# A change to a kernel

A Trainium2 kernel in raw Bass. Each change is traced through the code before it is run; then its result is given, and at the end why.

## The inputs

From the reference program:

~~~python
kernel_name = 'mk_adaln_d2_jaxref_r4_0d3cc5'
~~~

The reference program's inputs, by name, type and shape:

~~~text
L0_attn_x: float32 [2, 2048, 256]
L0_attn_Wqkv: float32 [256, 768]
L0_attn_Wg: float32 [256, 256]
L0_attn_bg: float32 [256]
L0_attn_Wp: float32 [256, 256]
L0_attn_bp: float32 [256]
L0_ffn_router_w: float32 [8, 256]
L0_ffn_w1: float32 [8, 256, 1024]
L0_ffn_b1: float32 [8, 1024]
L0_ffn_w2: float32 [8, 1024, 256]
L0_ffn_b2: float32 [8, 256]
L0_c: float32 [2, 256]
L0_wmod: float32 [256, 1536]
L1_attn_W1q: float32 [256, 256]
L1_attn_b1q: float32 [256]
L1_attn_W2q: float32 [256, 256]
L1_attn_b2q: float32 [256]
L1_attn_W1k: float32 [256, 256]
L1_attn_b1k: float32 [256]
L1_attn_W2k: float32 [256, 256]
L1_attn_b2k: float32 [256]
L1_attn_W1v: float32 [256, 256]
L1_attn_b1v: float32 [256]
L1_attn_W2v: float32 [256, 256]
L1_attn_b2v: float32 [256]
L1_attn_ln_w: float32 [256]
L1_attn_ln_b: float32 [256]
L1_ffn_centroids: float32 [8, 256]
L1_ffn_gamma: float32 [8, 256]
L1_ffn_beta: float32 [8, 256]
L1_ffn_W1: float32 [8, 1024, 256]
L1_ffn_b1: float32 [8, 1024]
L1_ffn_W2: float32 [8, 256, 1024]
L1_ffn_b2: float32 [8, 256]
L1_c: float32 [2, 256]
L1_wmod: float32 [256, 1536]
~~~

## The kernel

This version passes the check below. Parts that the changes do not touch are left out, as marked.

~~~python
import numpy as np
import concourse.bass as bass
from concourse import mybir
from contextlib import ExitStack
NAMES = [
    'L0_attn_x', 'L0_attn_Wqkv', 'L0_attn_Wg', 'L0_attn_bg', 'L0_attn_Wp', 'L0_attn_bp', 'L0_ffn_router_w',
    'L0_ffn_w1', 'L0_ffn_b1', 'L0_ffn_w2', 'L0_ffn_b2', 'L0_c', 'L0_wmod', 'L1_attn_W1q', 'L1_attn_b1q',
    'L1_attn_W2q', 'L1_attn_b2q', 'L1_attn_W1k', 'L1_attn_b1k', 'L1_attn_W2k', 'L1_attn_b2k', 'L1_attn_W1v',
    'L1_attn_b1v', 'L1_attn_W2v', 'L1_attn_b2v', 'L1_attn_ln_w', 'L1_attn_ln_b', 'L1_ffn_centroids',
    'L1_ffn_gamma', 'L1_ffn_beta', 'L1_ffn_W1', 'L1_ffn_b1', 'L1_ffn_W2', 'L1_ffn_b2', 'L1_c', 'L1_wmod']
def program(nc, d, out):
    f32, bf16, f32r = mybir.dt.float32, mybir.dt.bfloat16, mybir.dt.float32r
    i32, u32 = mybir.dt.int32, mybir.dt.uint32
    ALU, ACT, AX = mybir.AluOpType, mybir.ActivationFunctionType, mybir.AxisListType
    P = 128
    B, N, C = 2, 2048, 256
    T = B * N // P
    TB = T // B
    GT = 4
    G = T // GT
    GB = G // B
    GN = GT * P
    K = C // P
    H, D = 16, 16
    HC = P // D
    E, F = 8, 1024
    M = F // P
    CAP = N * 2 // E + 1
    RB = 114
    NB0 = B * CAP // RB
    JB = 3
    RN = JB * RB
    assert NB0 * RB == B * CAP
    NB1 = T + E - 1
    EPS = 1e-5
    ctx = ExitStack()
    with ctx:
        def sb(name, shape, dt=f32, on=ctx):
            return on.enter_context(nc.sbuf_tensor(name, shape, dt))
        def sem(name):
            return ctx.enter_context(nc.semaphore(name))
        norm_dram = nc.dram_tensor("norm_dram", [B * N, C], f32).ap()
        feat_dram = nc.dram_tensor("feat_dram", [B * N, C], f32).ap()
        acc_dram = nc.dram_tensor("acc_dram", [B * N, C], f32).ap()
        l1f = ExitStack()
        o_b2 = sb("o_b2", [P, E, C], on=l1f)
        l1r = ExitStack()
        best = sb("best", [P, T], on=l1r)
        alpha = sb("alpha", [P, T], on=l1r)
        alpha_rest = sb("alpha_rest", [P, T], on=l1r)
        top_rank = sb("top_rank", [P, T], on=l1r)
        tie = sb("tie", [P, T, E], on=l1r)
        hot = sb("hot", [P, T, E], on=l1r)
        in_tile = sb("in_tile", [P, E, T], on=l1r)
        upto = sb("upto", [P, E, T], on=l1r)
        place = sb("place", [P, T, E], on=l1r)
        place_of = sb("place_of", [P, T], on=l1r)
        row_of, block_of = sb("row_of", [P, T], on=l1r), sb("block_of", [P, T], on=l1r)
        restart = sb("restart", [P, E, T], on=l1r)
        n_blocks, blocks_upto, blocks_before = sb("n_blocks", [P, E], on=l1r), sb("blocks_upto", [P, E], on=l1r), sb("blocks_before", [P, E], on=l1r)
        beyond = sb("beyond", [P, NB1, E], on=l1r)
        below = sb("below", [P, P], on=l1r)
        weight_e = sb("weight_e", [P, E], on=l1r)
        iota_row, iota_block = sb("iota_row", [P, P], on=l1r), sb("iota_block", [P, NB1], on=l1r)
        NP1, CT = 6, 8
        pay1 = sb("pay1", [P, T, NP1], bf16, on=l1r)
        hot_row = sb("hot_row", [P, 2, CT, P], bf16, on=l1r)
        hot_block = sb("hot_block", [P, 2, CT, NB1], bf16, on=l1r)
        hot_pay1 = sb("hot_pay1", [P, 2, CT, NB1, NP1], bf16, on=l1r)
        packed1 = sb("packed1", [P, NB1, NP1], on=l1r)
        slot_free = sb("slot_free", [P, NB1], on=l1r)
        slot_alpha = sb("slot_alpha", [P, NB1], on=l1r)
        l1r.close()
        o_in = sb("o_in", [P, 2, C], on=l1f)
        oT1 = sb("oT1", [P, 2, K, P], on=l1f)
        o_mid = sb("o_mid", [P, F], on=l1f)
        o_midT = sb("o_midT", [P, M, P], on=l1f)
        o_b1 = sb("o_b1", [P, 2, M], on=l1f)
        o_y = sb("o_y", [P, C], on=l1f)
        o_part = sb("o_part", [P, B, C], on=l1f)
        o_out = sb("o_out", [P, 2, C], on=l1f)
        l1f.close()
        X = sb("X", [P, T, C])
        ident = sb("ident", [P, P])
# ... lines 85 to 95 left out
        gate_bias = sb("gate_bias", [P, K])
        slot_from, slot_to = sb("slot_from", [P, NB1], u32), sb("slot_to", [P, NB1], u32)
        slot_gate1 = sb("slot_gate1", [P, B, NB1])
        expert_of = sb("expert_of", [P, NB1], i32)
        gamma_col, beta_col = sb("gamma_col", [P, K, E]), sb("beta_col", [P, K, E])
        b1_cols = sb("b1_cols", [P, E, M])
        l0 = ExitStack()
        wmod = sb("wmod", [P, 2, K, 6 * C], on=l0)
        mag = sb("mag", [P, B, 2, C], on=l0)
# ... lines 105 to 132 left out
        lsum = sb("lsum", [P, 2, GT], on=l0)
        l0.close()
        l0f = ExitStack()
        w_raw = sb("w_raw", [P, 2, K * F], on=l0f)
        w_hi = sb("w_hi", [P, 2, 2, K * F], f32r, on=l0f)
# ... lines 138 to 145 left out
        low_half = sb("low_half", [P, 2], on=l0f)
        l0s = ExitStack()
        probT = sb("probT", [P, B, P], on=l0s)
        above = sb("above", [P, B, P], on=l0s)
# ... lines 150 to 176 left out
        packed = sb("packed", [P, E, NB0, NP0], on=l0s)
        l0s.close()
        picked = sb("picked", [P, 2, JB, C], on=l0f)
        pT = sb("pT", [P, K, RN], on=l0f)
# ... lines 181 to 184 left out
        y_out = sb("y_out", [P, 2, JB, C], on=l0f)
        l0f.close()
        e_w1 = sb("e_w1", [P, E, K, F])
        l1a = ExitStack()
        a_w1 = sb("a_w1", [P, 3, K, C], on=l1a)
        a_w2 = sb("a_w2", [P, 3, K, C], on=l1a)
# ... lines 191 to 206 left out
        a_out = sb("a_out", [P, GT, C], on=l1a)
        feat = sb("feat", [P, GT, C], on=l1a)
        feat_n = sb("feat_n", [P, GT, C], on=l1a)
        feat_gb, featT = a_out, aT
        l1a.close()
        e_w2 = sb("e_w2", [P, E, M, C])
        bank = [ctx.enter_context(nc.psum_tensor(f"bank{i}", [P, 512], f32)) for i in range(8)]
        x_loaded = [sem(f"x_loaded{n}") for n in range(4)]
        c_loaded, mod_loaded = sem("c_loaded"), [sem(f"mod_loaded{n}") for n in range(3)]
        w_loaded, wp_loaded, w_scaled = sem("w_loaded"), sem("wp_loaded"), sem("w_scaled")
        const_made = sem("const_made")
        c_ready, c_wide_ready = sem("c_ready"), sem("c_wide_ready")
        modp_ready, mod_step = sem("modp_ready"), sem("mod_step")
        rowp_ready, row_copied, row_step = sem("rowp_ready"), sem("row_copied"), sem("row_step")
        stats_made, mv_made, ve_made, rstd_made = sem("stats_made"), sem("mv_made"), sem("ve_made"), sem("rstd_made")
        xn_made, xT_ready, hT_made = sem("xn_made"), sem("xT_ready"), sem("hT_made")
# ... lines 223 to 252 left out
        fT_ready, fT_made, rl_ready, logit_made = sem("fT_ready"), sem("fT_made"), sem("rl_ready"), sem("logit_made")
        feat_stored, base_stored = sem("feat_stored"), sem("base_stored")
        ew2_in, o_in_ready, l1_small = sem("ew2_in"), sem("o_in_ready"), sem("l1_small")
        s_const, s_step, best_tanh, count_ready = sem("s_const"), sem("s_step"), sem("best_tanh"), sem("count_ready")
        row_hot, block_hot, pay_hot, pack_ready = sem("row_hot"), sem("block_hot"), sem("pay_hot"), sem("pack_ready")
        o_gathered, o_scattered = [sem(f"o_gathered{u}") for u in range(2)], [sem(f"o_scattered{u}") for u in range(2)]
# ... lines 259 to 272 left out
        PARTS = ((0, 1), (1, 2), (2, GB), (GB, G))
        def wait(eng, s, v):
            if not isinstance(v, int) or v > 0:
                eng.wait_ge(s, v)
        def steps(eng, step):
            step(0)
            step(1)
            with eng.Fori(0, 2) as i:
                for u in range(2):
                    step(2 * i + 2 + u, u)
            for g in range(6, G + 1):
                step(g)
        def norms(g):
            at = isinstance(g, int)
            if at and g == 0:
                return None, NL0 + 2, None, NL0 + 3
            if at and g > G - 3:
                n = NL0 + 4 * (G - 2) + 3 * (g - (G - 2))
                return n, None, n + 1, n + 2
            n = NL0 + 4 * g
            return n, n + 1, n + 2, n + 3
        def norms_before(g):
            return norms(g - 1) if isinstance(g, int) else tuple(n - 4 for n in norms(g))
        @block.sync
        def _(sp):
# ... lines 298 to 301 left out
            def load_x(n):
                g0, g1 = PARTS[n]
                sp.dma_start(X[:, g0 * GT:g1 * GT], xv[:, g0 * GT:g1 * GT]).then_inc(x_loaded[n], 16)
# ... lines 305 to 332 left out
            def load_expert(e):
                sp.dma_start(w_raw[:, 0].rearrange("p (k f) -> p k f", k=K), w1_v[:, bass.ds(e, 1)].rearrange("p e k f -> p (e k) f")).then_inc(w_in, 16)
                sp.dma_start(w_raw[:, 1].rearrange("p (m c) -> p m c", m=M), w2_v[:, bass.ds(e, 1)].rearrange("p e m c -> p (e m) c")).then_inc(w_in, 16)
# ... lines 336 to 353 left out
            def store_step(g, u=None):
                if isinstance(g, int) and g == 0:
                    return
                sp.wait_ge(xn_made, GT * (norms(g)[2] + 1))
                sp.dma_start(feat_v[:, bass.ds((g - 1) * GT, GT)], feat_n[:]).then_inc(feat_stored, 16)
                sp.wait_ge(fg_step, 2 * g)
                sp.dma_start(out_v[:, bass.ds((g - 1) * GT, GT)], X[:, bass.ds((g - 1) * GT, GT)]).then_inc(base_stored, 16)
            steps(sp, store_step)
            sp.wait_ge(feat_stored, 16 * G)
            sp.wait_ge(base_stored, 16 * G)
            sp.dma_start(gamma_col[:], d['gamma']).then_inc(l1_small, 16)
            sp.dma_start(beta_col[:], d['beta']).then_inc(l1_small, 16)
# ... lines 366 to 371 left out
            for u in range(2):
                sp.wait_ge(o_scattered[u], 16 * ((NB1 + 1 - u) // 2))
        ROWS_AT = (1, 2)
        SLOT_STATS, SLOT_APPLY, SLOT_TURN, SLOT_LOGITS, SLOT_SOFTMAX = 6, 7, 8, 9, 10
        SLOTS = SLOT_SOFTMAX + GT * (GB - 1) + 2
        def first_pair(i):
            return isinstance(i, int) and i == 0
        def pT_count(e, r):
            return 14 * e + (4, 10, 14)[r]
        def blocks1(eng, block):
            for n in range(2):
                block(n, n, 0)
            with eng.Fori(1, (NB1 - 3) // 2) as i:
                for u in range(2):
                    block(2 * i + u, u, i)
            for n in range(NB1 - 3, NB1):
                block(n, n % 2, n // 2)
        def l1_row(b, a):
            src = l_row[:, :, a] if a < 2 else row[:, 1, :, (2, 1, 3)[a - 2]]
            return src[:, bass.ds(b, 1)]
        def reciprocal_root(pool, n):
            pool.wait_ge(ve_made, n)
            nc.gpsimd.tensor_tensor(rstd[:], var_eps[:], half[:], ALU.pow).then_inc(rstd_made, 1)
        @block.gpsimd
        def _(pool):
# ... lines 397 to 457 left out
            def gather(q):
                if q >= 2:
                    pool.wait_ge(turned, q - 1)
                for j in range(JB):
                    blk = q * JB + j
                    nc.gpsimd.indirect_dma_start(out=picked[0:RB, q % 2, j], out_offset=None, in_=norm_dram,
                                                 in_offset=bass.IndirectOffsetOnAxis(ap=slot_tok[0:RB, blk // NB0, blk % NB0:blk % NB0 + 1], axis=0)
                                                 ).then_inc(gathered[q % 2], 16)
            def scatter(q):
                if q % JB == 0 and q:
                    for u in range(2):
                        pool.wait_ge(scattered[u], 16 * JB * ((q + 1 - u) // 2))
                for j in range(JB):
                    blk = q * JB + j
                    pool.wait_ge(f_made, blk + 1)
                    nc.gpsimd.indirect_dma_start(out=acc_dram, out_offset=bass.IndirectOffsetOnAxis(ap=slot_tok[0:RB, blk // NB0, blk % NB0:blk % NB0 + 1], axis=0),
                                                 in_=y_out[0:RB, q % 2, j], in_offset=None, compute_op=ALU.add).then_inc(scattered[q % 2], 16)
            def hidden_rest(q):
                for m in range(M):
                    pool.wait_ge(hid_hi_made, M * q + m + 1)
                    nc.gpsimd.tensor_tensor(hid_lo[:, m], hid[:, m % 4], hid_hi[:, m].bitcast(f32), ALU.subtract).then_inc(hid_lo_made, 1)
            gather(0)
            gather(1)
# ... lines 481 to 497 left out
            def all_tiles(ap):
                return ap.to_broadcast([P, GT, C])
            def x_of(g):
                return X[:, bass.ds(g * GT, GT)]
            def add_ln_bias(g, n, b):
                pool.wait_ge(xn_made, GT * (n + 1))
                nc.gpsimd.tensor_tensor(x_of(g), x_of(g), all_tiles(l1_row(b, 1)), ALU.add).then_inc(lnb_added, 1)
# ... lines 505 to 519 left out
                    nc.gpsimd.tensor_tensor(x_of(h), x_of(h), feat_gb[:], ALU.add).then_inc(fg_step, 1)
                if n_next is not None:
                    add_ln_bias(g + 2, n_next, (g + 2) // GB)
                if not (isinstance(g, int) and g == G):
                    reciprocal_root(pool, n_out + 1)
            steps(pool, pool_step)
            pool.wait_ge(base_stored, 16 * G)
            imp = dict(channel_multiplier=0, allow_small_or_imprecise_dtypes=True)
            nc.gpsimd.iota(weight_e[:], [[-1, E]], base=E, **imp).then_inc(s_const, 1)
            nc.gpsimd.memset(below[:], 1.0).then_inc(s_const, 1)
            nc.gpsimd.memset(restart[:], 1.0).then_inc(s_const, 1)
            nc.gpsimd.iota(iota_row[:], [[1, P]], base=0, **imp).then_inc(s_const, 1)
            nc.gpsimd.iota(iota_block[:], [[1, NB1]], base=0, **imp).then_inc(s_const, 1)
            nc.gpsimd.iota(pay1[:, :, 0], [[0, T]], base=0, channel_multiplier=1, allow_small_or_imprecise_dtypes=True).then_inc(s_const, 1)
            nc.gpsimd.iota(pay1[:, :, 1], [[1, T]], base=0, **imp).then_inc(s_const, 1)
            nc.gpsimd.memset(pay1[:, :, 5], 1.0).then_inc(s_const, 1)
            pool.wait_ge(s_const, 8)
            nc.gpsimd.affine_select(out=below[:], in_=below[:], compare_op=ALU.is_ge, fill=0.0, base=-1,
                                    pattern=[[1, P]], channel_multiplier=-1).then_inc(s_const, 1)
            nc.gpsimd.memset(restart[:, :, 0:1], 0.0).then_inc(s_const, 1)
            pool.wait_ge(s_const, 10)
            pool.wait_ge(s_step, 28)
            with pool.Fori(0, T // CT // 2) as i:
                for u in range(2):
                    c = 2 * i + u
                    pool.wait_ge(block_hot, c + 1)
                    pool.wait_ge(pack_ready, c + 1)
                    nc.gpsimd.tensor_tensor(hot_pay1[:, u], hot_block[:, u].rearrange("p t (h o) -> p t h o", o=1).to_broadcast([P, CT, NB1, NP1]),
                                            pay1[:, bass.ds(c * CT, CT)].rearrange("p t (o n) -> p t o n", o=1).to_broadcast([P, CT, NB1, NP1]),
                                            ALU.mult).then_inc(pay_hot, 1)
            pool.wait_ge(feat_stored, 16 * G)
            pool.wait_ge(s_step, 36)
            def gather1(n):
                if n >= 2:
                    pool.wait_ge(o_turned, n - 1)
                nc.gpsimd.indirect_dma_start(out=o_in[:, n % 2], out_offset=None, in_=feat_dram,
                                             in_offset=bass.IndirectOffsetOnAxis(ap=slot_from[:, n:n + 1], axis=0)).then_inc(o_gathered[n % 2], 16)
            def scatter1(n):
                pool.wait_ge(o_made1, n + 1)
                nc.gpsimd.indirect_dma_start(out=out, out_offset=bass.IndirectOffsetOnAxis(ap=slot_to[:, n:n + 1], axis=0), in_=o_out[:, n % 2],
                                             in_offset=None, bounds_check=B * N - 1, oob_is_err=False, compute_op=ALU.add).then_inc(o_scattered[n % 2], 16)
            for n in range(NB1 + 3):
                if n < NB1:
                    gather1(n)
                if n >= 3:
                    scatter1(n - 3)
        @block.scalar
        def _(act):
            act.wait_ge(c_loaded, 32)
            nc.scalar.activation(c_act[:], c_sb[:], ACT.Silu).then_inc(c_ready, 1)
            def copy_rows(l, b):
                for h in range(2):
                    act.wait_ge(rowp_ready, 2 * (B * l + b) + h + 1)
                    nc.scalar.activation(row[:, l, b, 2 * h:2 * h + 2], bank[h][:].rearrange("p (a c) -> p a c", a=2), ACT.Copy).then_inc(row_copied, 1)
            def modulate(g, l, w, n, u):
                for k in range(K):
                    act.wait_ge(xT_ready, K * n + k + 1)
                    nc.scalar.activation(hT[:, u, k], bank[k][:], ACT.Identity, scale=mod_col[:, l, w + 1, k, g:g + 1],
                                         bias=mod_col[:, l, w, k, g:g + 1]).then_inc(hT_made, 1)
            act.wait_ge(mod_step, 2)
            def turned_k(g, c):
                act.wait_ge(kt_ready, K * g + c + 1)
                nc.scalar.activation(k_tok[:, c], bank[6][:].rearrange("p (a c) -> p a c", a=GT), ACT.Copy).then_inc(kt_made, 1)
# ... lines 583 to 614 left out
            def round_weights(e, v):
                act.wait_ge(w_in, 32 * (e + 1))
                for a in range(2):
                    for h in range(2):
                        part = slice(h * F, (h + 1) * F)
                        nc.scalar.activation(w_hi[:, v, a, part], w_raw[:, a, part], ACT.Copy).then_inc(w_hi_made, 1)
# ... lines 621 to 639 left out
            def mid_and_k(g, s):
                for a in range(3):
                    for m in range(K):
                        n = 2 * a + m
                        act.wait_ge(mid_ready, 6 * g + n + 1)
                        nc.scalar.activation(midT[:, a, m], bank[2 + n % 2][:], ACT.Gelu, bias=a_bias[:, a, m:m + 1]).then_inc(mid_made, 1)
                for m in range(K):
                    act.wait_ge(k2_ready, K * g + m + 1)
                    nc.scalar.activation(akT[:, s, m], bank[m][:], ACT.Identity, bias=a_bias[:, 4, m:m + 1]).then_inc(k2_made, 1)
                for c in range(K):
                    act.wait_ge(kk_ready, K * g + c + 1)
                    nc.scalar.activation(ak_tok[:, s, c], bank[2 + c][:].rearrange("p (a c) -> p a c", a=GT), ACT.Copy).then_inc(kk_made, 1)
            mid_and_k(0, 0)
            def act_step(g, u=None):
                u = g % 2 if u is None else u
                if not (isinstance(g, int) and g >= G - 1):
                    mid_and_k(g + 1, 1 - u)
                if not (isinstance(g, int) and g == 0):
                    for k in range(K):
                        act.wait_ge(fT_ready, K * (g - 1) + k + 1)
                        nc.scalar.activation(featT[:, k], bank[k][:], ACT.Copy).then_inc(fT_made, 1)
            steps(act, act_step)
            act.wait_ge(s_step, 1)
            nc.scalar.activation(alpha[:], best[:], ACT.Tanh, scale=0.5).then_inc(best_tanh, 1)
            def act_block(n, u, pair):
                act.wait_ge(o_b1_made, n + 1)
                for m in range(M):
                    if m % 4 == 0:
                        act.wait_ge(o_midT_ready, 2 * n + 1 + m // 4)
                    nc.scalar.activation(o_midT[:, m], bank[3 + m // 4][:, (m % 4) * P:(m % 4 + 1) * P], ACT.Relu,
                                         bias=o_b1[:, u, m:m + 1]).then_inc(o_midT_made, 1)
            blocks1(act, act_block)
        @block.vector
        def _(dve):
            dve.wait_ge(c_ready, 1)
            nc.vector.tensor_copy(c_wide[:], c_act[:].rearrange("p l k (b o) -> p l k b o", o=1).to_broadcast([P, 2, K, B, P])).then_inc(c_wide_ready, 1)
            def copy_columns(l, w0, w1, n, src):
                dve.wait_ge(modp_ready, n + 1)
                to = mod_col[:, l, w0:w1]
                nc.vector.tensor_copy(to.rearrange("p w k b -> p (w k b)"), src[:, 0:(w1 - w0) * K * B]).then_inc(mod_step, 1)
                dve.wait_ge(mod_step, 2 * n + 1)
                scales = to.rearrange("p (s w) k b -> p s w (k b)", w=2)[:, :, 1]
                nc.vector.tensor_scalar(scales, scales, 1.0, None, ALU.add).then_inc(mod_step, 1)
                dve.wait_ge(mod_step, 2 * n + 2)
# ... lines 684 to 704 left out
            def tiles_of(g):
                return [X[:, bass.ds(g * GT + j, 1)].rearrange("p a c -> p (a c)") for j in range(GT)]
            def normalise(g, n, u, stored=None):
                layer_norm(tiles_of(g), [xn[:, u, j] for j in range(GT)], n, stored, u)
            def layer_norm(tile, to, n, stored=None, u=None, before=None):
                ln_stats(tile, n)
                ln_apply(tile, to, n, stored, u, before)
            def ln_stats(tile, n):
                nc.vector.memset(mean[:], 0.0).then_inc(stats_made, 1)
                for j in range(GT):
                    nc.vector.bn_stats(stat[:, j], tile[j]).then_inc(stats_made, 1)
                dve.wait_ge(stats_made, (GT + 1) * (n + 1))
                even, odd = [stat[:, :, 3 * a:3 * a + 3] for a in range(2)]
                nc.vector.tensor_tensor(mean_dif[:], even[:, :, 1], odd[:, :, 1], ALU.subtract).then_inc(mv_made, 1)
                nc.vector.tensor_tensor(mean[:], even[:, :, 1], odd[:, :, 1], ALU.add).then_inc(mv_made, 1)
                nc.vector.scalar_tensor_tensor(spread[:], even[:, :, 2], C * EPS, odd[:, :, 2], ALU.add, ALU.add).then_inc(mv_made, 1)
                dve.wait_ge(mv_made, 5 * n + 3)
                nc.vector.scalar_tensor_tensor(mean_dif[:], mean_dif[:], 0.25, mean_dif[:], ALU.mult, ALU.mult).then_inc(mv_made, 1)
                nc.vector.tensor_scalar(mean[:], mean[:], 0.5, None, ALU.mult).then_inc(mv_made, 1)
                dve.wait_ge(mv_made, 5 * n + 5)
                nc.vector.scalar_tensor_tensor(var_eps[:], spread[:], 1.0 / C, mean_dif[:], ALU.mult, ALU.add).then_inc(ve_made, 1)
            def ln_apply(tile, to, n, stored=None, u=None, before=None):
                if stored is not None:
                    dve.wait_ge(n_stored[u], 16 * stored)
                if before:
                    wait(dve, *before)
                dve.wait_ge(rstd_made, n + 1)
                for j in range(GT):
                    nc.vector.tensor_scalar(to[j], tile[j], mean[:, j:j + 1], rstd[:, j:j + 1],
                                            ALU.subtract, ALU.mult).then_inc(xn_made, 1)
                dve.wait_ge(xn_made, GT * (n + 1))
            n = 0
            for b in range(B):
# ... lines 738 to 776 left out
                for s in range(SLOTS):
# ... lines 778 to 803 left out
                    if i >= 0 and s % GT == SLOT_SOFTMAX % GT:
# ... lines 805 to 808 left out
                        nc.vector.tensor_tensor(lg[:, u], lp, lmax[:, u].rearrange("p (t o) -> p t o", o=1).to_broadcast([P, GT, E]),
                                                ALU.subtract).then_inc(lsub_made, 1)
                    if i >= 0 and s % GT == (SLOT_SOFTMAX + 1) % GT:
                        dve.wait_ge(lexp_made, g + 1)
# ... lines 813 to 824 left out
            ROUNDS, LOW = 15, 28
# ... lines 826 to 832 left out
            dve.wait_ge(pay_step, 1)
            nc.vector.tensor_tensor(gate_rest[:], prob[:], pay[:, :, :, 2], ALU.subtract).then_inc(pay_step, 1)
            dve.wait_ge(pay_step, 2)
            nc.vector.tensor_copy(pay[:, :, :, 3], gate_rest[:]).then_inc(pay_step, 1)
            dve.wait_ge(pay_step, 3)
            nc.vector.tensor_tensor(pay[:, :, :, 4], gate_rest[:], pay[:, :, :, 3], ALU.subtract).then_inc(pay_step, 1)
            dve.wait_ge(pt_ready, 1)
            nc.vector.tensor_copy(probT[:], bank[0][:, 0:B * P].rearrange("p (b t) -> p b t", b=B)).then_inc(pt_made, 1)
# ... lines 841 to 883 left out
            dve.wait_ge(r_step, 3)
            nc.vector.tensor_tensor(need[:], need[:], bank[1][:, B:2 * B], ALU.subtract).then_inc(r_step, 1)
            dve.wait_ge(r_step, 4)
            for b in range(B):
# ... lines 888 to 906 left out
            ROUND = 1.5 * 2 ** 23
# ... lines 908 to 944 left out
            def modulate_picked(n, r):
# ... lines 946 to 954 left out
                dve.wait_ge(pT_made, pT_count(n[2], r) - 1)
                nc.vector.tensor_tensor(pT_lo[:, u], pT[:], pT_hi[:, u].bitcast(f32), ALU.subtract).then_inc(pT_made, 1)
                dve.wait_ge(pT_made, pT_count(n[2], r))
            def split_weights(e, v, pieces):
                for n in pieces:
                    a, part = n // 2, slice(n % 2 * F, (n % 2 + 1) * F)
                    dve.wait_ge(w_hi_made, 4 * e + n + 1)
                    nc.vector.tensor_tensor(w_lo[:, v, a, part], w_raw[:, a, part], w_hi[:, v, a, part].bitcast(f32),
                                            ALU.subtract).then_inc(w_lo_made, 1)
            for n in range(2):
                dve.sem_inc(f_read, 1)
            def next_bias(e, v):
                nc.vector.tensor_scalar(b1_now[:, v], b1_col[:, bass.ds(e, 1)].rearrange("p e m -> p (e m)"), 1.0, None, ALU.mult).then_inc(b1_made, 1)
# ... lines 968 to 1011 left out
            def scaled_norm(tile, tmp, b, scale, add, to, n, k, *before):
                for w in before:
                    wait(dve, *w)
                for j in range(GT):
                    nc.vector.scalar_tensor_tensor(tmp[j], tile[j], mean[:, j:j + 1], l1_row(b, scale).rearrange("p b c -> p (b c)"),
                                                   ALU.subtract, ALU.mult).then_inc(ln_scaled, 1)
                dve.wait_ge(ln_scaled, GT * (k + 1))
                dve.wait_ge(rstd_made, n + 1)
                for j in range(GT):
                    nc.vector.scalar_tensor_tensor(to[j], tmp[j], rstd[:, j:j + 1], add[j], ALU.mult, ALU.add).then_inc(xn_made, 1)
                dve.wait_ge(xn_made, GT * (n + 1))
            def modulate_x(g, b):
                for k in range(K):
                    dve.wait_ge(aT_ready, K * g + k + 1)
                    nc.vector.tensor_scalar(aT[:, k], bank[k][:], mod_col[:, 1, 1, k, bass.ds(b, 1)], mod_col[:, 1, 0, k, bass.ds(b, 1)],
                                            ALU.mult, ALU.add).then_inc(aT_made, 1)
            def q_done(g, s):
                for m in range(K):
                    dve.wait_ge(q2_ready, K * g + m + 1)
                    nc.vector.tensor_scalar(aqT[:, s, m], bank[m][:], a_bias[:, 3, m:m + 1], 1.0 / float(np.sqrt(np.float32(C * 512))),
                                            ALU.add, ALU.mult).then_inc(q2_made, 1)
            def v_done(g, s):
                for m in range(2):
                    dve.wait_ge(v2_ready, 2 * g + m + 1)
                    nc.vector.tensor_tensor(av_tok[:, s, 2 * m:2 * m + 2], bank[2 + m][:].rearrange("p (a c) -> p a c", a=2),
                                            b2v_row[:].rearrange("p (o c) -> p o c", o=1).to_broadcast([P, 2, C]), ALU.add).then_inc(v2_made, 1)
# ... lines 1038 to 1047 left out
            def dve_step(g, u=None):
# ... lines 1049 to 1065 left out
                if n_x is not None:
                    layer_norm(feat_tiles, [feat_n[:, j] for j in range(GT)], n_f, before=(feat_stored, 16 * h))
                def logits_done():
                    if n_x is not None:
                        dve.wait_ge(rl_ready, h + 1)
                        nc.vector.tensor_copy(logit[:, bass.ds(h * GT, GT)], bank[2][:, 0:GT * E].rearrange("p (t e) -> p t e", t=GT)).then_inc(logit_made, 1)
# ... lines 1072 to 1085 left out
                dve.wait_ge(state_made, 5 * g + 5)
                dve.wait_ge(ao_ready, GT * (g + 1))
                from_bank = [bank[6 + j // 2][:, (j % 2) * C:(j % 2 + 1) * C] for j in range(GT)]
                ln_stats(from_bank, n_out)
                scaled_norm(from_bank, out_tiles, g // GB, 0, tiles_of(g), tiles_of(g), n_out, 2 * g, (fg_step, 2 * g), (lnb_added, g + 1))
            steps(dve, dve_step)
            dve.wait_ge(base_stored, 16 * G)
            dve.wait_ge(logit_made, G)
            def over_e(ap):
                return ap.rearrange("p (t o) -> p t o", o=1).to_broadcast([P, T, E])
            nc.vector.tensor_reduce(best[:], logit[:], AX.X, ALU.max).then_inc(s_step, 1)
            dve.wait_ge(s_step, 1)
            nc.vector.tensor_tensor(tie[:], logit[:], over_e(best[:]), ALU.is_equal).then_inc(s_step, 1)
            dve.wait_ge(s_step, 2)
            dve.wait_ge(s_const, 10)
            nc.vector.tensor_tensor(tie[:], tie[:], weight_e[:].rearrange("p (o e) -> p o e", o=1).to_broadcast([P, T, E]), ALU.mult).then_inc(s_step, 1)
            dve.wait_ge(s_step, 3)
            nc.vector.tensor_reduce(top_rank[:], tie[:], AX.X, ALU.max).then_inc(s_step, 1)
            dve.wait_ge(s_step, 4)
            nc.vector.tensor_tensor(hot[:], tie[:], over_e(top_rank[:]), ALU.is_equal).then_inc(s_step, 1)
            dve.wait_ge(count_ready, 1)
            nc.vector.tensor_copy(in_tile[:], bank[1][:, 0:T * E].rearrange("p (t e) -> p e t", e=E)).then_inc(s_step, 1)
            dve.wait_ge(s_step, 6)
            nc.vector.tensor_tensor_scan(upto[:].rearrange("p e t -> p (e t)"), restart[:].rearrange("p e t -> p (e t)"),
                                         in_tile[:].rearrange("p e t -> p (e t)"), 0.0, ALU.mult, ALU.add).then_inc(s_step, 1)
            dve.wait_ge(s_step, 7)
            ROUND = 1.5 * 2 ** 23
            nc.vector.tensor_scalar(n_blocks[:], upto[:, :, T - 1], 1.0 / P, (P - 1) / P - 0.5 + 0.5 / P, ALU.mult, ALU.add).then_inc(s_step, 1)
            for k, step in enumerate((ROUND, -ROUND)):
                dve.wait_ge(s_step, 8 + k)
                nc.vector.tensor_scalar(n_blocks[:], n_blocks[:], step, None, ALU.add).then_inc(s_step, 1)
            dve.wait_ge(s_step, 10)
            nc.vector.tensor_tensor_scan(blocks_upto[:], ones[:, 0:E], n_blocks[:], 0.0, ALU.mult, ALU.add).then_inc(s_step, 1)
            dve.wait_ge(s_step, 11)
            nc.vector.tensor_tensor(blocks_before[:], blocks_upto[:], n_blocks[:], ALU.subtract).then_inc(s_step, 1)
            dve.wait_ge(s_step, 12)
            nc.vector.scalar_tensor_tensor(upto[:], blocks_before[:].rearrange("p (e o) -> p e o", o=1).to_broadcast([P, E, T]), float(P),
                                           upto[:], ALU.mult, ALU.add).then_inc(s_step, 1)
            dve.wait_ge(s_step, 13)
            nc.vector.tensor_tensor(upto[:], upto[:], in_tile[:], ALU.subtract).then_inc(s_step, 1)
            dve.wait_ge(s_step, 14)
            nc.vector.tensor_tensor(place[:], bank[0][:, 0:T * E].rearrange("p (t e) -> p t e", e=E), upto[:].rearrange("p e t -> p t e"),
                                    ALU.add).then_inc(s_step, 1)
            dve.wait_ge(s_step, 15)
            nc.vector.tensor_tensor(place[:], place[:], hot[:], ALU.mult).then_inc(s_step, 1)
            dve.wait_ge(s_step, 16)
            nc.vector.tensor_reduce(place_of[:], place[:], AX.X, ALU.add).then_inc(s_step, 1)
            dve.wait_ge(s_step, 17)
            nc.vector.tensor_scalar(block_of[:], place_of[:], 1.0 / P, 0.5 / P - 0.5, ALU.mult, ALU.add).then_inc(s_step, 1)
            for k, step in enumerate((ROUND, -ROUND)):
                dve.wait_ge(s_step, 18 + k)
                nc.vector.tensor_scalar(block_of[:], block_of[:], step, None, ALU.add).then_inc(s_step, 1)
            dve.wait_ge(s_step, 20)
            nc.vector.scalar_tensor_tensor(row_of[:], block_of[:], -float(P), place_of[:], ALU.mult, ALU.add).then_inc(s_step, 1)
            nc.vector.tensor_tensor(beyond[:], iota_block[:].rearrange("p (h o) -> p h o", o=1).to_broadcast([P, NB1, E]),
                                    blocks_upto[:].rearrange("p (o e) -> p o e", o=1).to_broadcast([P, NB1, E]), ALU.is_ge).then_inc(s_step, 1)
            dve.wait_ge(s_step, 22)
            nc.vector.tensor_reduce(slot_free[:], beyond[:], AX.X, ALU.add).then_inc(s_step, 1)
            dve.wait_ge(s_step, 23)
            nc.vector.tensor_scalar(expert_of[:], slot_free[:], float(E - 1), None, ALU.min).then_inc(s_step, 1)
            dve.wait_ge(best_tanh, 1)
            nc.vector.tensor_scalar(alpha[:], alpha[:], 0.5, 0.5, ALU.mult, ALU.add).then_inc(s_step, 1)
            dve.wait_ge(s_step, 25)
            nc.vector.tensor_copy(pay1[:, :, 2], alpha[:]).then_inc(s_step, 1)
            dve.wait_ge(s_step, 26)
            nc.vector.tensor_tensor(alpha_rest[:], alpha[:], pay1[:, :, 2], ALU.subtract).then_inc(s_step, 1)
            dve.wait_ge(s_step, 27)
            nc.vector.tensor_copy(pay1[:, :, 3], alpha_rest[:]).then_inc(s_step, 1)
            dve.wait_ge(s_step, 28)
            nc.vector.tensor_tensor(pay1[:, :, 4], alpha_rest[:], pay1[:, :, 3], ALU.subtract).then_inc(s_step, 1)
            with dve.Fori(0, T // CT // 2) as i:
                for u in range(2):
                    c = 2 * i + u
                    dve.wait_ge(pack_ready, c + 1)
                    for hot_of, iota, n, of, done in ((hot_block, iota_block, NB1, block_of, block_hot), (hot_row, iota_row, P, row_of, row_hot)):
                        nc.vector.tensor_tensor(hot_of[:, u], iota[:].rearrange("p (o h) -> p o h", o=1).to_broadcast([P, CT, n]),
                                                of[:, bass.ds(c * CT, CT)].rearrange("p (t o) -> p t o", o=1).to_broadcast([P, CT, n]),
                                                ALU.is_equal).then_inc(done, 1)
            dve.wait_ge(pack_ready, T // CT + 2)
            nc.vector.tensor_copy(packed1[:].rearrange("p h n -> p (h n)"), bank[2][:, 0:NB1 * NP1]).then_inc(s_step, 1)
            dve.wait_ge(s_step, 30)
            nc.vector.scalar_tensor_tensor(slot_from[:], packed1[:, :, 1], float(P), packed1[:, :, 0], ALU.mult, ALU.add).then_inc(s_step, 1)
            nc.vector.tensor_scalar(slot_free[:], packed1[:, :, 5], -float(B * N), float(B * N), ALU.mult, ALU.add).then_inc(s_step, 1)
            nc.vector.tensor_tensor(slot_alpha[:], packed1[:, :, 2], packed1[:, :, 3], ALU.add).then_inc(s_step, 1)
            dve.wait_ge(s_step, 33)
            nc.vector.tensor_tensor(slot_to[:], slot_free[:], slot_from[:], ALU.add).then_inc(s_step, 1)
            nc.vector.tensor_tensor(slot_alpha[:], slot_alpha[:], packed1[:, :, 4], ALU.add).then_inc(s_step, 1)
            dve.wait_ge(s_step, 35)
            nc.vector.scalar_tensor_tensor(slot_gate1[:, 1], packed1[:, :, 1], float(TB), slot_alpha[:], ALU.is_ge, ALU.mult).then_inc(s_step, 1)
            dve.wait_ge(s_step, 36)
            nc.vector.tensor_tensor(slot_gate1[:, 0], slot_alpha[:], slot_gate1[:, 1], ALU.subtract).then_inc(s_step, 1)
            dve.wait_ge(s_step, 37)
            dve.wait_ge(l1_small, 64)
            for n in range(2):
                dve.sem_inc(o_y_made, 1)
            def expert(n):
                return dve.value_load(expert_of[0:1, bass.ds(n, 1)], min_val=0, max_val=E - 1)
            def bias_and_middle(n, u):
                nc.vector.tensor_scalar(o_b1[:, u], b1_cols[:, bass.ds(expert(n), 1)].rearrange("p e m -> p (e m)"), 1.0, None, ALU.mult).then_inc(o_b1_made, 1)
                for h in range(2):
                    dve.wait_ge(o_mid_ready, 2 * n + h + 1)
                    nc.vector.tensor_copy(o_mid[:, h * 512:(h + 1) * 512], bank[1 + h][:]).then_inc(o_mid_made, 1)
            def modulate1(n, u):
                e = expert(n)
                dve.wait_ge(o_turned, n + 1)
                for k in range(K):
                    nc.vector.tensor_scalar(oT1[:, u, k], bank[0][:, k * P:(k + 1) * P], gamma_col[:, k, bass.ds(e, 1)], beta_col[:, k, bass.ds(e, 1)],
                                            ALU.mult, ALU.add).then_inc(oT_modulated, 1)
# ... lines 1194 to 1196 left out
            def dve_block(n, u, pair):
                if not (isinstance(n, int) and n >= NB1 - 2):
                    modulate1(n + 2, u)
                if not (isinstance(n, int) and n >= NB1 - 1):
                    bias_and_middle(n + 1, 1 - u)
                e = expert(n)
# ... lines 1203 to 1214 left out
        def _(pe):
            def columns(l, w0, w1, to):
                for w in range(w0, w1):
                    for m in range(K):
                        at = ((w - w0) * K + m) * B
                        col = (0, 1, 3, 4)[w] * C + m * P
                        for k in range(K):
                            last = nc.tensor.matmul(to[:, at:at + B], wmod[:, l, k, col:col + P], c_act[:, l, k], start=k == 0, stop=k == K - 1)
                last.then_inc(modp_ready, 1)
            def rows(l, b):
                for h in range(2):
                    for k in range(K):
                        last = nc.tensor.matmul(bank[h][:], c_wide[:, l, k, b], wmod[:, l, k, (2 + 2 * h) * C:(4 + 2 * h) * C],
                                                start=k == 0, stop=k == K - 1)
                    last.then_inc(rowp_ready, 1)
# ... lines 1230 to 1233 left out
            def turn(n, u):
                for k in range(K):
                    for j in range(GT):
                        pe.wait_ge(xn_made, GT * n + j + 1)
                        last = nc.tensor.transpose(bank[k][:, j * P:(j + 1) * P], xn[:, u, j, k * P:(k + 1) * P], ident[:])
                    last.then_inc(xT_ready, 1)
# ... lines 1240 to 1249 left out
                def turn_k(g, c):
                    pe.wait_ge(qkp_made, 2 * (K * g + c) + 1)
                    wait(pe, kt_made, K * g + c)
                    for j in range(GT):
                        last = nc.tensor.transpose(bank[6][:, j * P:(j + 1) * P], kT[:, c, j * P:(j + 1) * P], ident[:])
                    last.then_inc(kt_ready, 1)
                def add_kv(g, c, u, end):
                    pe.wait_ge(kt_made, K * g + c + 1)
                    pe.wait_ge(v_made, K * (g + 1))
                    for j in range(GT):
                        nc.tensor.matmul(bank[7][:, c * (P + 2):c * (P + 2) + P], k_tok[:, c, j], v_tok[:, u, j, c * P:(c + 1) * P],
                                         start=False, stop=False, skip_group_check=True)
                        last = nc.tensor.matmul(bank[7][:, c * (P + 2) + P:(c + 1) * (P + 2)], k_tok[:, c, j], v_tok[:, u, j, C:C + 2],
                                                start=False, stop=j == GT - 1, skip_group_check=True)
                    if end:
                        last.then_inc(kv_added, 1)
# ... lines 1266 to 1346 left out
            ROUNDS = 15
# ... lines 1348 to 1375 left out
            def turn_picked(q, u, round_):
                pe.wait_ge(gathered[u], 16 * JB * round_)
                for k in range(K):
                    for j in range(JB):
                        last = nc.tensor.transpose(bank[k][:, j * RB:(j + 1) * RB], picked[0:RB, u, j, k * P:(k + 1) * P], ident[0:RB, 0:RB])
                last.then_inc(turned, 1)
# ... lines 1382 to 1419 left out
            def turn_x(n):
                for k in range(K):
                    for j in range(GT):
                        pe.wait_ge(xn_made, GT * n + j + 1)
                        last = nc.tensor.transpose(bank[k][:, j * P:(j + 1) * P], xa[:, j, k * P:(k + 1) * P], ident[:])
                    last.then_inc(aT_ready, 1)
# ... lines 1426 to 1479 left out
                def scores(j):
                    t = slice(j * P, (j + 1) * P)
                    for c in range(K):
                        last = nc.tensor.matmul(bank[4][:, (j % 2) * P:(j % 2 + 1) * P], akT[:, u, c, t], aqT[:, u, c, t], start=c == 0, stop=c == K - 1)
                    last.then_inc(sc_ready, 1)
# ... lines 1485 to 1532 left out
            def expert(n):
                return pe.value_load(expert_of[0:1, bass.ds(n, 1)], min_val=0, max_val=E - 1)
            def turn1(n, u, pair):
                pe.wait_ge(o_gathered[u], 16 * (pair + 1))
                if not (isinstance(n, int) and n == 0):
                    pe.wait_ge(oT_modulated, K * n)
                for k in range(K):
                    last = nc.tensor.transpose(bank[0][:, k * P:(k + 1) * P], o_in[:, u, k * P:(k + 1) * P], ident[:])
                last.then_inc(o_turned, 1)
            def first_layer(n, u):
                e = expert(n)
                pe.wait_ge(oT_modulated, K * (n + 1))
                for h in range(2):
                    for k in range(K):
                        last = nc.tensor.matmul(bank[1 + h][:], oT1[:, u, k], e_w1[:, bass.ds(e, 1), k, h * 512:(h + 1) * 512].rearrange("p e f -> p (e f)"),
                                                start=k == 0, stop=k == K - 1)
                    last.then_inc(o_mid_ready, 1)
# ... lines 1550 to 1574 left out
def kernel(**inputs):
    import concourse.bacc as _bacc
    from concourse.bass_utils import run_bass_kernel_spmd as _run
    nc, arrays = build(_bacc, inputs)
    r = _run(nc, [arrays], core_ids=[0])
    return r.results[0]["y_dram"].reshape(2, 2048, 256)
def build(_bacc, inputs):
# ... lines 1582 to 1599 left out
    for n in used:
        arrays[f"{n}_in"] = a[n]
        d[n] = nc.dram_tensor(f"{n}_in", a[n].shape, mybir.dt.from_np(a[n].dtype), kind="ExternalInput").ap()
    y = nc.dram_tensor("y_dram", (4096, 256), mybir.dt.float32, kind="ExternalOutput").ap()
# ... lines 1604 to 1606 left out
~~~

## The check

Each version is built for the chip and then run in the instruction-level simulator with its race detector on. The run must end, and the outputs must be finite and agree with the reference within bounds. A version can fail by a data race, a semaphore race, a deadlock, NaN or inf, wrong values, a read of memory that it has not written, or a refusal by the build. The simulator fills memory that was never written with NaN and refuses most reads of bytes that still belong to an earlier tile.

## Change 1, to the kernel above

~~~diff
--- before.py
+++ after.py
@@ -44,33 +44,6 @@
         acc_dram = nc.dram_tensor("acc_dram", [B * N, C], f32).ap()
         l1f = ExitStack()
         o_b2 = sb("o_b2", [P, E, C], on=l1f)
-        l1r = ExitStack()
-        best = sb("best", [P, T], on=l1r)
-        alpha = sb("alpha", [P, T], on=l1r)
-        alpha_rest = sb("alpha_rest", [P, T], on=l1r)
-        top_rank = sb("top_rank", [P, T], on=l1r)
-        tie = sb("tie", [P, T, E], on=l1r)
-        hot = sb("hot", [P, T, E], on=l1r)
-        in_tile = sb("in_tile", [P, E, T], on=l1r)
-        upto = sb("upto", [P, E, T], on=l1r)
-        place = sb("place", [P, T, E], on=l1r)
-        place_of = sb("place_of", [P, T], on=l1r)
-        row_of, block_of = sb("row_of", [P, T], on=l1r), sb("block_of", [P, T], on=l1r)
-        restart = sb("restart", [P, E, T], on=l1r)
-        n_blocks, blocks_upto, blocks_before = sb("n_blocks", [P, E], on=l1r), sb("blocks_upto", [P, E], on=l1r), sb("blocks_before", [P, E], on=l1r)
-        beyond = sb("beyond", [P, NB1, E], on=l1r)
-        below = sb("below", [P, P], on=l1r)
-        weight_e = sb("weight_e", [P, E], on=l1r)
-        iota_row, iota_block = sb("iota_row", [P, P], on=l1r), sb("iota_block", [P, NB1], on=l1r)
-        NP1, CT = 6, 8
-        pay1 = sb("pay1", [P, T, NP1], bf16, on=l1r)
-        hot_row = sb("hot_row", [P, 2, CT, P], bf16, on=l1r)
-        hot_block = sb("hot_block", [P, 2, CT, NB1], bf16, on=l1r)
-        hot_pay1 = sb("hot_pay1", [P, 2, CT, NB1, NP1], bf16, on=l1r)
-        packed1 = sb("packed1", [P, NB1, NP1], on=l1r)
-        slot_free = sb("slot_free", [P, NB1], on=l1r)
-        slot_alpha = sb("slot_alpha", [P, NB1], on=l1r)
-        l1r.close()
         o_in = sb("o_in", [P, 2, C], on=l1f)
         oT1 = sb("oT1", [P, 2, K, P], on=l1f)
         o_mid = sb("o_mid", [P, F], on=l1f)
@@ -210,6 +183,31 @@
         feat_gb, featT = a_out, aT
         l1a.close()
         e_w2 = sb("e_w2", [P, E, M, C])
+        best = sb("best", [P, T])
+        alpha = sb("alpha", [P, T])
+        alpha_rest = sb("alpha_rest", [P, T])
+        top_rank = sb("top_rank", [P, T])
+        tie = sb("tie", [P, T, E])
+        hot = sb("hot", [P, T, E])
+        in_tile = sb("in_tile", [P, E, T])
+        upto = sb("upto", [P, E, T])
+        place = sb("place", [P, T, E])
+        place_of = sb("place_of", [P, T])
+        row_of, block_of = sb("row_of", [P, T]), sb("block_of", [P, T])
+        restart = sb("restart", [P, E, T])
+        n_blocks, blocks_upto, blocks_before = sb("n_blocks", [P, E]), sb("blocks_upto", [P, E]), sb("blocks_before", [P, E])
+        beyond = sb("beyond", [P, NB1, E])
+        below = sb("below", [P, P])
+        weight_e = sb("weight_e", [P, E])
+        iota_row, iota_block = sb("iota_row", [P, P]), sb("iota_block", [P, NB1])
+        NP1, CT = 6, 8
+        pay1 = sb("pay1", [P, T, NP1], bf16)
+        hot_row = sb("hot_row", [P, 2, CT, P], bf16)
+        hot_block = sb("hot_block", [P, 2, CT, NB1], bf16)
+        hot_pay1 = sb("hot_pay1", [P, 2, CT, NB1, NP1], bf16)
+        packed1 = sb("packed1", [P, NB1, NP1])
+        slot_free = sb("slot_free", [P, NB1])
+        slot_alpha = sb("slot_alpha", [P, NB1])
         bank = [ctx.enter_context(nc.psum_tensor(f"bank{i}", [P, 512], f32)) for i in range(8)]
         x_loaded = [sem(f"x_loaded{n}") for n in range(4)]
         c_loaded, mod_loaded = sem("c_loaded"), [sem(f"mod_loaded{n}") for n in range(3)]
@@ -523,7 +521,6 @@
                 if not (isinstance(g, int) and g == G):
                     reciprocal_root(pool, n_out + 1)
             steps(pool, pool_step)
-            pool.wait_ge(base_stored, 16 * G)
             imp = dict(channel_multiplier=0, allow_small_or_imprecise_dtypes=True)
             nc.gpsimd.iota(weight_e[:], [[-1, E]], base=E, **imp).then_inc(s_const, 1)
             nc.gpsimd.memset(below[:], 1.0).then_inc(s_const, 1)
@@ -548,6 +545,7 @@
                                             pay1[:, bass.ds(c * CT, CT)].rearrange("p t (o n) -> p t o n", o=1).to_broadcast([P, CT, NB1, NP1]),
                                             ALU.mult).then_inc(pay_hot, 1)
             pool.wait_ge(feat_stored, 16 * G)
+            pool.wait_ge(base_stored, 16 * G)
             pool.wait_ge(s_step, 36)
             def gather1(n):
                 if n >= 2:
@@ -1089,7 +1087,6 @@
                 ln_stats(from_bank, n_out)
                 scaled_norm(from_bank, out_tiles, g // GB, 0, tiles_of(g), tiles_of(g), n_out, 2 * g, (fg_step, 2 * g), (lnb_added, g + 1))
             steps(dve, dve_step)
-            dve.wait_ge(base_stored, 16 * G)
             dve.wait_ge(logit_made, G)
             def over_e(ap):
                 return ap.rearrange("p (t o) -> p t o", o=1).to_broadcast([P, T, E])
~~~

### Trace

1. The diff, in order.
 - Hunk 1 removes the `l1r` stack: 30 scratch buffers, from `best` to `slot_alpha`, that sat after `o_b2` in the `l1f` region.
 - Hunk 2 declares the same names, shapes and dtypes on `ctx`, after `e_w2`.
 - Hunk 3 drops `pool.wait_ge(base_stored, 16 * G)` after `steps(pool, pool_step)`.
 - Hunk 4 adds that wait after the `feat_stored` wait, before `gather1`.
 - Hunk 5 drops the DVE wait for `base_stored` after `steps(dve, dve_step)`.
 - Banks, increments and indices do not change.

2. Old addresses. `l1f` closes before `X` is allocated, so its buffers overlay `X` (32*256*4 = 32768 bytes). `o_b2` takes 8192 bytes, then came the `l1r` scratch. The two removed waits protected the last store of `X` from scratch writes. In the new place the scratch no longer lies under `X`, so that reason is gone.

3. Do the remaining `l1f` buffers still wait for `X` to be stored? `o_in` is written by `gather1`, after the moved pool wait. `o_b1` is written by DVE after `l1_small` 64. SP issues the printed `l1_small` loads after `sp.wait_ge(base_stored, 16 * G)`, and an ordinary count of 64 needs those too. `oT1` follows `o_turned`, which follows `o_gathered`. `scatter1` into `out` also follows the moved wait. These accesses stay ordered.

4. Size of the moved scratch, in bytes per partition, with T=32, E=8, NB1=39.
 - Four [P,T]: 512. Five T*E buffers: 5120, running 5632.
 - `place_of`, `row_of`, `block_of`: 384, running 6016. `restart`: 1024, running 7040.
 - Three [P,E]: 96, running 7136. `beyond`: 1248, running 8384.
 - `below` 512, `weight_e` 32, `iota_row` 512, `iota_block` 156: running 9596. `pay1` 384: 9980.
 - `hot_row` 4096: 14076. `hot_block` 1248: 15324. `hot_pay1` 7488: 22812. `packed1` 936: 23748. Two [P,NB1]: 24060.

5. Does it fit? `X` 32768, `e_w1` 65536, `e_w2` 65536, `ident` 512 and scratch 24060 give 188412. `row` is indexed `[:, l, b, 2h:2h+2]` over C, which implies 2*2*4*256*4 = 16384: 204796. `l_row`, if persistent, has B*2*C*4 = 4096: 208892. `logit` 1024, `mod_col` 128, gamma and beta 128, `b1_cols` 256, slot tables and `expert_of` 780 make 211208. The Trainium skill's SBUF page gives about 208 KiB usable, 212992 bytes. About 1.8 KB remains for `ones`, the statistics and other small tensors in the omitted declarations 85 to 95. The total cannot be closed from the printed lines. It is tight but may fit, so a build refusal stays possible.

6. What lies under the new scratch? `l1a` opens after `e_w1` and closes before `e_w2`, so `e_w2` and anything after it start at the base of `l1a`. `e_w2` covers the first 65536 bytes of it. The question is whether `l1a` is longer than that.

7. Length of `l1a`, from printed uses, taking 4-byte elements where the declaration is omitted.
 - `a_w1`, `a_w2`: 3*2*256*4 = 6144 each, 12288.
 - `xa` and `aT`: 4096 each, running 20480.
 - `midT[:, a, m]`, a<3, m<2, 512 columns: 12288, running 32768.
 - `akT`, `aqT`, `ak_tok`, `av_tok`, each with two `s` halves: 8192 each, running 65536.
 - `a_out`, `feat`, `feat_n`, printed as the last three: 4096 each, running 77824.
 State, biases and score buffers would add more. The dtypes in lines 191 to 206 are unseen; 4-byte data is the likely reading, since the ordinary `sb` default is `f32` and transposes use the `f32` `ident`.

8. On that reading `feat_n` starts at 73728 or later relative to `l1a`, and new scratch occupies 65536 to 89596. At the minimum, `feat_n` covers scratch offsets 8192 to 12288: the end of `beyond`, then `below`, `weight_e`, `iota_row`, `iota_block`, `pay1` and the start of `hot_row`. A further 2 to 4 KB in `l1a` shifts it onto `hot_row` and `hot_block`. The scratch extends nearly to the top of SBUF, so a longer `l1a` does not escape it.

9. Who last reads `feat_n`? In `store_step(G)` SP waits for `xn_made`, then issues `sp.dma_start(feat_v[...], feat_n[:]).then_inc(feat_stored, 16)`. `feat_stored` = 16*G = 128 marks that read as done. PE's transposes read `feat`, and `logit_made` G covers those through `rl_ready`.

10. Does DVE wait for that DMA? `layer_norm(..., before=(feat_stored, 16 * h))` covers stores before the current group, so at the last one it asks for seven stores, 112, and not the eighth. After `steps`, DVE now waits for `logit_made` G only. Its subsequent waits up to its last scratch write are `s_step`, `s_const`, `count_ready`, `best_tanh`, `pack_ready`. The printed lines give none of these a `feat_stored` ancestor: pool reaches `s_const` 10 before its `feat_stored` wait. DVE's `beyond`, `pay1`, `hot_row` and `hot_block` writes are thus unordered with the eighth store's read.

11. Does pool wait? After its last step it writes `weight_e`, `below`, `restart`, `iota_row`, `iota_block` and `pay1` at once. `pool.wait_ge(feat_stored, 16 * G)` comes only after the `hot_pay1` loop. `pool_step` is partly left out; the fragment shown ends with `fg_step`, which SP waits on after it has issued the feature DMA. That does not order pool behind the DMA's completion.

12. Did the former waits close it? They required `base_stored` 128, whose final DMA SP issues after the last feature store. The DMA page of the Trainium skill says completion is not FIFO per issuing engine, so even that was no formal cover for `feat_n`. It did not need to be, because the scratch was then under `X`. The new placement carries a dependency that no printed wait meets.

13. Other aliases: `feat_gb` is `a_out`, read by pool in its last `x_of(h)` addition; at the minimum it covers scratch offsets 0 to 4096. DVE's first writes of `best` and `tie` precede its `s_const` wait. With `base_stored` gone, any order against pool's last read would have to come from omitted `dve_step` lines. This is a second, less certain conflict.

14. Weighing. `X` and the output are still guarded. Space may be short, which would stop the build first, though the countable total stays below the limit. The strongest fault is new scratch over the tail of `l1a`, with DVE and pool writing while the last DMA of `feat_n` is unordered. The forecast is a data race, with doubt left by the unseen dtypes and sizes.

Verdict before the run: it fails with a data race (chance of passing: 27 in 100).

### Result

The version failed with a data race.

~~~text
RaceCondition: Single-core race (core 0)
WRITE(slot_free) without proper synchronization with prior op READ(feat_n) that updates feat_stored to 128, but this WRITE only waited on feat_stored >= 112. The prior op is SDMA packets on HWDGE queue of SP (qSPDynamicHW) engines 0,1,2,3,4,5,6,7,8,9,10,11,12,13,14,15 (#86 on engine 0).
Prior Instruction I-305 :  SP DMACopy wait:S[xn_made]>=192 out=[dt.float32@feat_dram_set+917504:[[256, 128], [32768, 4], [1, 256]]] in=[dt.float32@feat_n_set:[[1024, 128], [256, 4], [1, 256]]] queue=qSPDynamicHW mode=Copy oob_is_err=True cce_op=AluOpType.bypass single_packet=False ant_dge_precooked=True  update:S[feat_stored]+=16
Current Instruction I-6770 : DVE TensorReduce wait:S[s_step]>=22 out=[dt.float32@slot_free_set:[[39, 128], [1, 39]]] in=[dt.float32@beyond_set:[[312, 128], [8, 39], [1, 8]]] op=AluOpType.add axis=AxisListType.X  update:S[s_step]++1
~~~

## Trying a fix

Step 10 found it. READ(feat_n) is SP's eighth feature store, raising feat_stored to 128; DVE's WRITE(slot_free) has only 112 behind it. A repair must make DVE and Pool finish with the old l1a readers, steps 11 and 13 included, before scratch is written.

~~~diff
--- before.py
+++ after.py
@@ -522,4 +522,7 @@
                     reciprocal_root(pool, n_out + 1)
             steps(pool, pool_step)
+            pool.wait_ge(fg_step, 2 * G)
+            pool.wait_ge(logit_made, G)
+            pool.wait_ge(feat_stored, 16 * G)
             imp = dict(channel_multiplier=0, allow_small_or_imprecise_dtypes=True)
             nc.gpsimd.iota(weight_e[:], [[-1, E]], base=E, **imp).then_inc(s_const, 1)
@@ -1088,4 +1091,6 @@
                 scaled_norm(from_bank, out_tiles, g // GB, 0, tiles_of(g), tiles_of(g), n_out, 2 * g, (fg_step, 2 * g), (lnb_added, g + 1))
             steps(dve, dve_step)
+            dve.wait_ge(fg_step, 2 * G)
+            dve.wait_ge(feat_stored, 16 * G)
             dve.wait_ge(logit_made, G)
             def over_e(ap):
~~~

Both scratch writers now wait for feat_stored 128; fg_step 16 covers Pool's feat_gb reads and logit_made 8 covers PE's `feat` transposes. All three counts are already awaited elsewhere and come from the finished steps, so no cycle appears. Scratch stays away from X and base_stored stays late. The allocation has already passed the build. The remaining risk is another alias, in the left-out l1a or earlier regions, that the first race hid. Chance of passing: 84 in 100.

The patched version passed the check.

The pass confirms that the missing order was behind the race; a chip did not run the patched version. The patch cures the fault but adds more order: DVE's and Pool's first scratch work loses its overlap with the last feature store. The `fg_step` and `logit_made` waits were not tested alone, and step 13's conflict is unproven. "Both scratch writers" is wrong: ACT writes `alpha`, after `s_step` 1. Pool's later `feat_stored` wait is now redundant. "A repair must make DVE and Pool finish" is too strong: Pool's `hot_pay1` writes come after `s_step` 28, which DVE raises after its own new `feat_stored` wait. By the layout inferred below, that DVE wait should be enough for `feat_n`.

## Why change 1 failed

The rule comes from the message and the DMA page of the Trainium skill: a count short of the full completion increment does not show that a DMA is done. In the passing kernel `o_b2` (8192 bytes) plus the scratch (24060) came to about 32252, inside `X` (32768), so the scratch never met `feat_n`. A chip has the same missing order, so the stored features could be corrupted if the DMA were late (not run).

The trace in hindsight. Steps 9 and 10 decided it, apart from the buffers that step 10 names.

Step 10 is false in "DVE's `beyond`, `pay1`, `hot_row` and `hot_block` writes": by the sizes of step 4 `slot_free` starts at about scratch offset 23748, so the 4096-byte `feat_n` starts between about 19652 and 23904, beyond all four. Pool's immediate writes in step 11 lie below it too. The likely overlaps are late `hot_pay1`, `packed1`, `slot_free` and perhaps `slot_alpha`.

Step 12 is false in "even that was no formal cover for `feat_n`". The hazard is a write after a read, and within one ring a later packet's write comes after an earlier packet's read. Both SP stores have 128 partitions outermost and use the same 16 rings, so `base_stored` 128 comes after the last read of `feat_n`. The wait that hunk 5 removed would have ordered `slot_free` as well, so the race needed both the move and that removal.

Steps 7 and 8 rested on omitted `l1a` declarations; their minimum holds as a lower bound, but `feat_n` starts over 11 KB above it. Step 13's second conflict rested on it. `a_out` likely lies over `hot_row`, `hot_block` or early `hot_pay1`, written after `s_const` 10, which Pool raises after its last `feat_gb` read. The patched version adds a `fg_step` wait there, so its pass does not decide step 13.

Step 1 miscounts: the moved buffers from `best` to `slot_alpha` are 28, not 30; the sizes in step 4 are right.

The result settles step 5's doubt: the scratch fits.

To carry over. When scratch moves onto another closed region, list the last readers of that region's buffers, DMAs included, and check that each new writer is ordered after them: by the final completion count, not the previous group's, or by something that itself comes after those reads.
